# Moving four more of the first block's features from row gathers to table look-ups, with the start-up schedule, id places and slot order re-sized to match

A Trainium2 kernel in raw Bass, reviewed for correctness before it was run.

## The reference

~~~python
import numpy as np
import jax
import jax.numpy as jnp
def _softmax(x, axis=-1):
    return jax.nn.softmax(x, axis=axis)
def _gelu(x):
    return jax.nn.gelu(x, approximate=True)
def _silu(x):
    return jax.nn.silu(x)
def _sigmoid(x):
    return jax.nn.sigmoid(x)
def _layernorm(x, axis=-1, eps=1e-05):
    m = jnp.mean(x, axis=axis, keepdims=True)
    v = jnp.var(x, axis=axis, keepdims=True)
    return (x - m) / jnp.sqrt(v + eps)
def _scatter_add(tgt, idx, src, axis=0):
    return tgt.at[idx].add(src)
def _segment_sum(src, seg, n):
    return jax.ops.segment_sum(src, seg, n)
kernel_name = 'mk_dlrm_tower_d1_rec_r8_8f63c8'
def setup_inputs(seed: int=0):
    np.random.seed(seed)
    _w = jnp.asarray
    def _rec_inputs():
        import jax
        import jax.numpy as jnp
        _tk = jax.random.key(seed)
        ids = jnp.stack([jax.random.randint(jax.random.fold_in(_tk, 200 + f), (2048,), 0, v, jnp.int32) for f, v in enumerate([1250, 1000, 1250, 12500, 1250, 1000, 125000, 1000, 1250, 1000, 12500, 1250, 1250, 1250, 1250, 1250, 1250, 1000, 1250, 1250, 1000, 1250, 1000, 12500, 1000, 1000])], axis=1)
        tbl_0 = 0.05 * jax.random.normal(jax.random.fold_in(_tk, 500 + 0), (1250, 128), jnp.float32)
        tbl_1 = 0.05 * jax.random.normal(jax.random.fold_in(_tk, 500 + 1), (1000, 128), jnp.float32)
        tbl_2 = 0.05 * jax.random.normal(jax.random.fold_in(_tk, 500 + 2), (1250, 128), jnp.float32)
        tbl_3 = 0.05 * jax.random.normal(jax.random.fold_in(_tk, 500 + 3), (12500, 128), jnp.float32)
        tbl_4 = 0.05 * jax.random.normal(jax.random.fold_in(_tk, 500 + 4), (1250, 128), jnp.float32)
        tbl_5 = 0.05 * jax.random.normal(jax.random.fold_in(_tk, 500 + 5), (1000, 128), jnp.float32)
        tbl_6 = 0.05 * jax.random.normal(jax.random.fold_in(_tk, 500 + 6), (125000, 128), jnp.float32)
        tbl_7 = 0.05 * jax.random.normal(jax.random.fold_in(_tk, 500 + 7), (1000, 128), jnp.float32)
        tbl_8 = 0.05 * jax.random.normal(jax.random.fold_in(_tk, 500 + 8), (1250, 128), jnp.float32)
        tbl_9 = 0.05 * jax.random.normal(jax.random.fold_in(_tk, 500 + 9), (1000, 128), jnp.float32)
        tbl_10 = 0.05 * jax.random.normal(jax.random.fold_in(_tk, 500 + 10), (12500, 128), jnp.float32)
        tbl_11 = 0.05 * jax.random.normal(jax.random.fold_in(_tk, 500 + 11), (1250, 128), jnp.float32)
        tbl_12 = 0.05 * jax.random.normal(jax.random.fold_in(_tk, 500 + 12), (1250, 128), jnp.float32)
        tbl_13 = 0.05 * jax.random.normal(jax.random.fold_in(_tk, 500 + 13), (1250, 128), jnp.float32)
        tbl_14 = 0.05 * jax.random.normal(jax.random.fold_in(_tk, 500 + 14), (1250, 128), jnp.float32)
        tbl_15 = 0.05 * jax.random.normal(jax.random.fold_in(_tk, 500 + 15), (1250, 128), jnp.float32)
        tbl_16 = 0.05 * jax.random.normal(jax.random.fold_in(_tk, 500 + 16), (1250, 128), jnp.float32)
        tbl_17 = 0.05 * jax.random.normal(jax.random.fold_in(_tk, 500 + 17), (1000, 128), jnp.float32)
        tbl_18 = 0.05 * jax.random.normal(jax.random.fold_in(_tk, 500 + 18), (1250, 128), jnp.float32)
        tbl_19 = 0.05 * jax.random.normal(jax.random.fold_in(_tk, 500 + 19), (1250, 128), jnp.float32)
        tbl_20 = 0.05 * jax.random.normal(jax.random.fold_in(_tk, 500 + 20), (1000, 128), jnp.float32)
        tbl_21 = 0.05 * jax.random.normal(jax.random.fold_in(_tk, 500 + 21), (1250, 128), jnp.float32)
        tbl_22 = 0.05 * jax.random.normal(jax.random.fold_in(_tk, 500 + 22), (1000, 128), jnp.float32)
        tbl_23 = 0.05 * jax.random.normal(jax.random.fold_in(_tk, 500 + 23), (12500, 128), jnp.float32)
        tbl_24 = 0.05 * jax.random.normal(jax.random.fold_in(_tk, 500 + 24), (1000, 128), jnp.float32)
        tbl_25 = 0.05 * jax.random.normal(jax.random.fold_in(_tk, 500 + 25), (1000, 128), jnp.float32)
        _rk = jax.random.fold_in(_tk, 7)
        r_dense_features = -0.000520686 + 1.00062 * jax.random.normal(jax.random.fold_in(_rk, 101), (2048, 128), jnp.float32)
        W_top1 = 0.0405887 * jax.random.normal(jax.random.fold_in(_tk, 801), (607, 512), jnp.float32)
        W_top2 = 0.0441942 * jax.random.normal(jax.random.fold_in(_tk, 802), (512, 256), jnp.float32)
        W_top3 = 0.0625 * jax.random.normal(jax.random.fold_in(_tk, 803), (256, 1), jnp.float32)
        b_top1 = jnp.zeros((512,), jnp.float32)
        b_top2 = jnp.zeros((256,), jnp.float32)
        return (r_dense_features, ids, tbl_0, tbl_1, tbl_2, tbl_3, tbl_4, tbl_5, tbl_6, tbl_7, tbl_8, tbl_9, tbl_10, tbl_11, tbl_12, tbl_13, tbl_14, tbl_15, tbl_16, tbl_17, tbl_18, tbl_19, tbl_20, tbl_21, tbl_22, tbl_23, tbl_24, tbl_25, W_top1, b_top1, W_top2, b_top2, W_top3)
    r_dense_features, ids, tbl_0, tbl_1, tbl_2, tbl_3, tbl_4, tbl_5, tbl_6, tbl_7, tbl_8, tbl_9, tbl_10, tbl_11, tbl_12, tbl_13, tbl_14, tbl_15, tbl_16, tbl_17, tbl_18, tbl_19, tbl_20, tbl_21, tbl_22, tbl_23, tbl_24, tbl_25, W_top1, b_top1, W_top2, b_top2, W_top3 = _rec_inputs()
    def _L0_rec_setup():
        import jax, jax.numpy as jnp
        import numpy as np
        F = 26
        B, D = (2048, 128)
        _IU0, _IU1 = np.triu_indices(F + 1, k=1)
        _IU0 = jnp.asarray(_IU0)
        _IU1 = jnp.asarray(_IU1)
        key = jax.random.key(seed)
        k1, k2 = jax.random.split(key)
        dense_features = jax.random.normal(k1, (B, D), dtype=jnp.float32)
        sparse_features = jax.random.normal(k2, (B, F, D), dtype=jnp.float32)
        return {'dense_features': dense_features, 'sparse_features': sparse_features}
    _L0_rec_all = _L0_rec_setup()
    _L0_rec_in = {k: v for k, v in _L0_rec_all.items() if k in ()}
    del _L0_rec_all
    return {'r_dense_features': r_dense_features, 'ids': ids, 'tbl_0': tbl_0, 'tbl_1': tbl_1, 'tbl_2': tbl_2, 'tbl_3': tbl_3, 'tbl_4': tbl_4, 'tbl_5': tbl_5, 'tbl_6': tbl_6, 'tbl_7': tbl_7, 'tbl_8': tbl_8, 'tbl_9': tbl_9, 'tbl_10': tbl_10, 'tbl_11': tbl_11, 'tbl_12': tbl_12, 'tbl_13': tbl_13, 'tbl_14': tbl_14, 'tbl_15': tbl_15, 'tbl_16': tbl_16, 'tbl_17': tbl_17, 'tbl_18': tbl_18, 'tbl_19': tbl_19, 'tbl_20': tbl_20, 'tbl_21': tbl_21, 'tbl_22': tbl_22, 'tbl_23': tbl_23, 'tbl_24': tbl_24, 'tbl_25': tbl_25, 'W_top1': W_top1, 'b_top1': b_top1, 'W_top2': W_top2, 'b_top2': b_top2, 'W_top3': W_top3}
def reference(r_dense_features, ids, tbl_0, tbl_1, tbl_2, tbl_3, tbl_4, tbl_5, tbl_6, tbl_7, tbl_8, tbl_9, tbl_10, tbl_11, tbl_12, tbl_13, tbl_14, tbl_15, tbl_16, tbl_17, tbl_18, tbl_19, tbl_20, tbl_21, tbl_22, tbl_23, tbl_24, tbl_25, W_top1, b_top1, W_top2, b_top2, W_top3):
    import jax
    import jax.numpy as jnp
    def _L0_rec_ref(dense_features, sparse_features):
        import jax, jax.numpy as jnp
        import numpy as np
        F = 26
        B, D = (2048, 128)
        _IU0, _IU1 = np.triu_indices(F + 1, k=1)
        _IU0 = jnp.asarray(_IU0)
        _IU1 = jnp.asarray(_IU1)
        combined = jnp.concatenate([dense_features[:, None, :], sparse_features], axis=1)
        interactions = jnp.einsum('bfd,bgd->bfg', combined, combined)
        interactions_flat = interactions[:, _IU0, _IU1]
        return jnp.concatenate([dense_features, interactions_flat], axis=1)
    e = jnp.stack([tbl_0[ids[:, 0]], tbl_1[ids[:, 1]], tbl_2[ids[:, 2]], tbl_3[ids[:, 3]], tbl_4[ids[:, 4]], tbl_5[ids[:, 5]], tbl_6[ids[:, 6]], tbl_7[ids[:, 7]], tbl_8[ids[:, 8]], tbl_9[ids[:, 9]], tbl_10[ids[:, 10]], tbl_11[ids[:, 11]], tbl_12[ids[:, 12]], tbl_13[ids[:, 13]], tbl_14[ids[:, 14]], tbl_15[ids[:, 15]], tbl_16[ids[:, 16]], tbl_17[ids[:, 17]], tbl_18[ids[:, 18]], tbl_19[ids[:, 19]], tbl_20[ids[:, 20]], tbl_21[ids[:, 21]], tbl_22[ids[:, 22]], tbl_23[ids[:, 23]], tbl_24[ids[:, 24]], tbl_25[ids[:, 25]]], axis=1)
    z = _L0_rec_ref(r_dense_features, e)
    z = z.reshape(z.shape[0], -1)
    h = jnp.concatenate([z, r_dense_features], axis=1)
    h = jnp.maximum(h @ W_top1 + b_top1, 0.0)
    h = jnp.maximum(h @ W_top2 + b_top2, 0.0)
    y = h @ W_top3
    return y
_drawn_inputs = setup_inputs
def setup_inputs(seed=0):
    import zlib
    import numpy as np
    out = dict(_drawn_inputs(seed))
    spreads = {'b_top1': (0.0, 0.1), 'b_top2': (0.0, 0.1)}
    factors = {}
    for name, (base, spread) in spreads.items():
        noise = np.random.default_rng([zlib.crc32(name.encode()), seed]).standard_normal(out[name].shape)
        drawn = base * np.exp(spread * noise) if base else spread * noise
        out[name] = jnp.asarray(drawn.astype(out[name].dtype))
    for name, factor in factors.items():
        out[name] = (out[name] * factor).astype(out[name].dtype)
    return out
~~~

## The kernel before

This version passed the check below.

Parts that the change does not touch are left out, as marked.

~~~python
from contextlib import ExitStack
import numpy as np
import concourse.bass as bass
from concourse import mybir
F32, F32R, I32 = mybir.dt.float32, mybir.dt.float32r, mybir.dt.int32
ALU = mybir.AluOpType
RELU, ABS = mybir.ActivationFunctionType.Relu, mybir.ActivationFunctionType.Abs
P = 128
BATCH, D, FEATURES = 2048, 128, 26
TILES = BATCH // P
PER_BLOCK = 4
BLOCKS = TILES // PER_BLOCK
LAST = BLOCKS - 1
COLS = PER_BLOCK * P
PER_HALF = 2
HALF_COLS = PER_HALF * P
VECTORS = FEATURES + 1
REACH = (VECTORS - 1) // 2
PAIRS = VECTORS * REACH
H1, H2 = 512, 256
LAYER1, LAYER2 = H1 // P, H2 // P
TABLE_ROWS = [1250, 1000, 1250, 12500, 1250, 1000, 125000, 1000, 1250, 1000, 12500, 1250, 1250, 1250, 1250, 1250, 1250,
              1000, 1250, 1250, 1000, 1250, 1000, 12500, 1000, 1000]
SLOT_FEATURES = [6, 3, 10, 23, 2, 4, 8, 11, 12, 13, 14, 15, 16, 18, 19, 21, 1, 5, 7, 9, 17, 20, 0, 22, 24, 25]
SLOT_VECTORS = [0] + [f + 1 for f in SLOT_FEATURES]
GATHERED = [18, 14, 14, 14]
MOST_GATHERED = max(GATHERED)
IN_BLOCK = [FEATURES - n for n in GATHERED]
BLOCK_OF = [m for m in range(BLOCKS) for _ in range(IN_BLOCK[m])]
LOOKS = len(BLOCK_OF)
FIRST_LOOK = [sum(IN_BLOCK[:m]) for m in range(BLOCKS + 1)]
SLOT_ORDER = [list(reversed(range(8))), [4, 5, 6, 7, 0, 1, 2, 3, 8, 9, 10, 11], list(reversed(range(12))), list(range(12))]
LOOK_SLOT = [slot for order in SLOT_ORDER for slot in order]
LOOK_FEATURE = [SLOT_FEATURES[GATHERED[m] + LOOK_SLOT[s]] for s, m in enumerate(BLOCK_OF)]
ROWS_K = 125
ROWS_SPRAY = ROWS_K - ROWS_K % 16
CHUNKS = [TABLE_ROWS[f] // ROWS_K for f in LOOK_FEATURE]
TABLE_PLACES = 4
HOT_PLACES = 20
ID_PLACES = 5
LOOK_PLACES = 18
SPLIT_AHEAD = 2
AGAIN = [m > 0 and s - FIRST_LOOK[m] < TABLE_PLACES for s, m in enumerate(BLOCK_OF)]
TABLE_PLACE = []
for s, m in enumerate(BLOCK_OF):
    TABLE_PLACE.append(s if s < TABLE_PLACES else TABLE_PLACE[2 * FIRST_LOOK[m] - 1 - s if AGAIN[s] else s - TABLE_PLACES])
HIGH, LOW = range(2)
GROUPS = [[4, 4, 4, 3, 3], [4, 4, 3, 3], [4, 4, 3, 3], [4, 4, 3, 3]]
IN_QUAD = 4
QUADS = P // IN_QUAD
ROW_TILES = 2
AT_ONCE = 2
SQUARE = AT_ONCE * VECTORS
HALF_P = P // AT_ONCE
SPAN = P // IN_QUAD
LOADED = VECTORS + SPAN
PER_BANK = 8
FILLS = QUADS // PER_BANK
WRAPPED = VECTORS + REACH
F_PER_K = P // REACH
K_PAIRS = F_PER_K * REACH
K_TILES = 1 + PAIRS // K_PAIRS
PAIR_SLICES = K_TILES - 1
STORES = 2 * IN_QUAD
PAIR_LOADS = PAIR_SLICES * IN_QUAD
WEIGHT_LOADS = 7
SHORT_BANKS, LOOK_BANKS, OUT_BANKS = 3, 2, 2
ROW_COLS = {8: 0, 10: 16}
UNITS = [(m, 0, COLS) for m in range(LAST)] + [(LAST, 0, HALF_COLS), (LAST, HALF_COLS, HALF_COLS + P),
                                               (LAST, HALF_COLS + P, COLS)]
STORED = [(t, PER_HALF) for t in range(0, TILES - PER_HALF, PER_HALF)] + [(TILES - 2, 1), (TILES - 1, 1)]
OUTS = LAYER1 + LAYER2 + 1
FIRST, SECOND, THIRD = range(LAYER1), range(LAYER1, LAYER1 + LAYER2), LAYER1 + LAYER2
HALVES_AFTER = [[7, 6, 6, 5] for _ in range(LAST)]
OUTS_AFTER = [4, 6, 7, 7]
FIRST_MOVES = [6, 9, 9, 9]
PART_PAIRS = [(HIGH, HIGH), (HIGH, LOW), (LOW, HIGH)]
SPLIT_WEIGHTS = 2
SPLIT_BESIDE = 2
ACT_HOTS = [1, 2, 4, 5, 7]
LOOKS_BEFORE_TURN = 7
START_IDS_AHEAD = 5
DENSE_AFTER = 1
HIGH_PAIR = 6
def high_after(s):
    if s == HIGH_PAIR + 1:
        return []
    return [s + SPLIT_AHEAD, s + SPLIT_AHEAD + 1] if s == HIGH_PAIR else [s + SPLIT_AHEAD]
def group_slots(t, g):
    sizes = GROUPS[t // PER_BLOCK]
    first = sum(sizes[:g])
    return range(first, first + sizes[g])
def n_groups(t):
    return len(GROUPS[t // PER_BLOCK])
def groups_by(t):
    return sum(n_groups(i) for i in range(t + 1))
def evens_by(t):
    return sum((n_groups(i) + 1) // 2 for i in range(t + 1))
def odds_by(t):
    return sum(n_groups(i) // 2 for i in range(t + 1))
def turn_use(t, g):
    return groups_by(t - 1) + t * FILLS + g
def fill_use(t, b):
    return groups_by(t) + t * FILLS + b
def gathered_by(t, g):
    return sum(len(group_slots(i, g)) for i in range(t % ROW_TILES, t + 1, ROW_TILES) if g < n_groups(i))
def halves(s):
    c = CHUNKS[s]
    return [range(c // 2), range(c // 2, c)]
def splits_by(s):
    return AGAIN[:s + 1].count(False)
def loads_by(s):
    return sum(TABLE_PLACE[i] == TABLE_PLACE[s] and not AGAIN[i] for i in range(s + 1))
def look_place(s):
    m = BLOCK_OF[s]
    return (LOOK_PLACES - IN_BLOCK[m] if m % 2 == 0 else 0) + LOOK_SLOT[s]
def block_before(s):
    return next((BLOCK_OF[i] for i in reversed(range(FIRST_LOOK[BLOCK_OF[s]])) if look_place(i) == look_place(s)), None)
def chunks_before(s):
    return sum(CHUNKS[:s])
HALF_ENDS = [chunks_before(s) + part[-1] + 1 for s in range(LOOKS) for part in halves(s)]
def runs_of(s, h):
    part = halves(s)[h]
    place, n = (chunks_before(s) + part[0]) % HOT_PLACES, len(part)
    first = min(n, HOT_PLACES - place)
    return [run for run in ((part[0], first, place), (part[0] + first, n - first, 0)) if run[1]]
def by_act(half):
    s, h = divmod(half, 2)
    return h == 1 and s in ACT_HOTS
def hots_by_act(half):
    return sum(by_act(i) for i in range(half + 1))
def hots_by_dve(half):
    return half + 1 - hots_by_act(half)
def halves_beside(t, g):
    before = 2 * IN_BLOCK[0] + sum(HALVES_AFTER[i // PER_BLOCK][i % PER_BLOCK] for i in range(t - 1))
    beside = HALVES_AFTER[(t - 1) // PER_BLOCK][(t - 1) % PER_BLOCK]
    return before + 1 + (g - 1) * beside // (n_groups(t + ROW_TILES) - 2)
def free_places(half):
    if HALF_ENDS[half] <= HOT_PLACES:
        return 0
    last_read = HALF_ENDS[half] - 1 - HOT_PLACES
    return 1 + next(i for i, end in enumerate(HALF_ENDS) if last_read < end)
def look_steps(half):
    s, h = divmod(half, 2)
    part = list(halves(s)[h])
    return [("look", s, part[:2]), ("look", s, part[2:])]
def out_steps(v):
    return ([("product", v, i, k) for i in FIRST for k in range(K_TILES)]
            + [("product", v, i, k) for i in SECOND for k in range(LAYER1)] + [("third", v)])
def matmuls(step):
    return 2 * len(step[2]) if step[0] == "look" else 2
def merge(looks, outs, spread):
    at = [(spread * (i + 0.5) / len(looks), 0, i) for i in range(len(looks))]
    at += [((i + 0.5) / len(outs), 1, i) for i in range(len(outs))]
    return [(looks, outs)[which][i] for _, which, i in sorted(at)]
def work_after(t):
    m, u = divmod(t, PER_BLOCK)
    if m == LAST:
        half, one, two = out_steps(LAST), out_steps(LAST + 1), out_steps(LAST + 2)
        return [out_steps(LAST - 1)[:12], out_steps(LAST - 1)[12:-1], [],
                half[4:-1] + one[:2] + half[-1:] + one[2:-1] + two[:2] + one[-1:] + two[2:]][u]
    first = 2 * FIRST_LOOK[m + 1] + sum(HALVES_AFTER[m][:u])
    looks = [step for half in range(first, first + HALVES_AFTER[m][u]) for step in look_steps(half)]
    outs = out_steps(m - 1)[sum(OUTS_AFTER[:u]):sum(OUTS_AFTER[:u + 1])] if m > 0 else []
    if u == 0:
        return looks[:2 * SPLIT_BESIDE] + merge(looks[2 * SPLIT_BESIDE:], outs, 1.0)
    return merge(looks, outs, 0.8 if u == PER_BLOCK - 1 else 1.0)
def steps_after(t):
    ahead = [("turn", t + 1, g) for g in range(n_groups(t + 1))] if t + 1 < TILES else []
    m, u = divmod(t, PER_BLOCK)
    if m > 1 and u == 0:
        ahead = out_steps(m - 2)[-1:] + ahead
    if t == TILES - 2:
        ahead = ahead[:-1] + out_steps(LAST - 1)[-1:] + out_steps(LAST)[:4] + ahead[-1:]
    return ahead + work_after(t)
STEPS = [steps_after(t) for t in range(TILES)]
START = [step for half in range(2 * IN_BLOCK[0]) for step in look_steps(half)]
START[4 * LOOKS_BEFORE_TURN:4 * LOOKS_BEFORE_TURN] = [("turn", 0, g) for g in range(n_groups(0))]
def done_in(steps):
    ends = []
    for step in steps:
        if step[0] == "turn":
            ends.append(step)
        elif step[0] == "look" and step[2][-1] == CHUNKS[step[1]] - 1:
            ends.append(("look", step[1]))
        elif step[0] == "third":
            ends.append(("out", step[1], THIRD))
        elif step[0] == "product" and step[3] == (K_TILES if step[2] in FIRST else LAYER1) - 1:
            ends.append(("out", step[1], step[2]))
    return ends
ENDS = [done_in(steps) for steps in STEPS]
def looks_in(t):
    return [end[1] for end in ENDS[t] if end[0] == "look"]
def moves_by(t):
    return sum(len(move_parts(tile)) for tile in range(t + 1))
def move_parts(t):
    m, u = divmod(t, PER_BLOCK)
    return [(0, FIRST_MOVES[m]), (FIRST_MOVES[m], IN_BLOCK[m])] if u == 0 else [(0, IN_BLOCK[m])]
def out_number(v, i):
    return v * OUTS + i
def part_of(t):
    h = next(h for h, (first, tiles) in enumerate(STORED) if first <= t < first + tiles)
    return h, t - STORED[h][0]
def unit_parts(v):
    return [h for h, (first, _) in enumerate(STORED) if unit_of(first)[0] == v]
def unit_of(t):
    m, u = divmod(t, PER_BLOCK)
    v = next(v for v, (of, a, b) in enumerate(UNITS) if of == m and a <= u * P < b)
    return v, u - UNITS[v][1] // P
def unit_tiles(v):
    return (UNITS[v][2] - UNITS[v][1]) // P
def pair_rows():
# ... lines 213 to 217 left out
    for f in range(VECTORS):
        for k in range(1, REACH + 1):
            pair = SLOT_VECTORS[f], SLOT_VECTORS[(f + k) % VECTORS]
            rows.append(at[min(pair), max(pair)])
    return rows
def build(nc, dense, ids, ids_by_feature, tables, W1, b1, W2, b2, W3, y):
    with ExitStack() as ctx:
        def sb(name, shape, dt=F32):
            return ctx.enter_context(nc.sbuf_tensor(name, shape, dt))
        def sem(name):
            return ctx.enter_context(nc.semaphore(name))
        def bank(name):
            return ctx.enter_context(nc.psum_tensor(name, [P, 512], F32))
        all_ids = sb("all_ids", [P, TILES, MOST_GATHERED], I32)
        spread_ids = sb("spread_ids", [P, ID_PLACES, COLS], I32)
        rows = sb("rows", [P, ROW_TILES, MOST_GATHERED, D])
        whole_table, low_table, high_table = [], [], []
        for i in range(TABLE_PLACES):
            shape = [P, max(CHUNKS[s] for s in range(LOOKS) if TABLE_PLACE[s] == i), D]
            with nc.sbuf_tensor(f"whole_table{i}", shape, F32) as whole:
# ... lines 238 to 246 left out
        first_use = sb("first_use", [P, 1])
        looked_up = sb("looked_up", [P, LOOK_PLACES, COLS])
        all_combined = sb("all_combined", [P, P * VECTORS + LOADED - SQUARE])
        combined = all_combined[:, 0:P * VECTORS].rearrange("d (p v) -> d p v", v=VECTORS)
        all_dots = sb("all_dots", [P, SQUARE * PER_HALF * QUADS])
        with nc.sbuf_tensor("dense_cols", [P, 2, COLS], F32) as dense_cols:
# ... lines 253 to 255 left out
        with nc.sbuf_tensor("pairs", [P, PAIR_SLICES, COLS], F32) as pairs:
# ... lines 257 to 259 left out
        with nc.sbuf_tensor("w1_again", [P, H1], F32) as w1_again:
# ... lines 261 to 263 left out
        with nc.sbuf_tensor("w1", [P, K_TILES, H1], F32) as w1:
# ... lines 265 to 274 left out
        block_scratch = [nc.dram_tensor(f"block_scratch{i}", (P, WRAPPED, PER_HALF * QUADS), F32).ap() for i in range(2)]
        last_scratch = [nc.dram_tensor(f"last_scratch{i}", (P, WRAPPED, STORED[2 * LAST + i][1] * QUADS), F32).ap()
# ... lines 277 to 281 left out
        ids_loaded = sem("ids_loaded")
        spread_loaded = [sem(f"spread_loaded{i}") for i in range(ID_PLACES)]
        table_loaded = [sem(f"table_loaded{i}") for i in range(TABLE_PLACES)]
        table_high = sem("table_high")
# ... lines 286 to 295 left out
        row_bank_ready = sem("row_bank_ready")
        gathered = [[sem(f"gathered{i}_{g}") for g in range(max(len(of) for of in GROUPS))] for i in range(ROW_TILES)]
        dense_loaded = [sem(f"dense_loaded{i}") for i in range(2)]
        one_hot_ready = sem("one_hot_ready")
# ... lines 300 to 329 left out
        def landed(t, g):
            return gathered[t % ROW_TILES][g], 16 * gathered_by(t, g)
        def part_stored(h):
            if h < 2 * LAST:
                return scratch_stored[h % 2], STORES * 16 * (h // 2 + 1)
            return scratch_stored[2 + h - 2 * LAST], STORES * 16
        def loaded(v):
            return pairs_loaded[max(0, v - LAST + 1)], PAIR_LOADS * len(unit_parts(v)) * 16 * (v + 1 if v < LAST else 1)
        def copied(n):
            return (out_copied, n + 1) if n < LAST * OUTS else (late_copied, n + 1 - LAST * OUTS)
        def dots_of(h):
            first, tiles = STORED[h]
# ... lines 342 to 348 left out
        def scratch_of(h):
            return block_scratch[h % 2] if h < 2 * LAST else last_scratch[h - 2 * LAST]
        def store_dots(h, j):
            to, of = scratch_of(h)[j * SPAN:(j + 1) * SPAN], dots_of(h)
# ... lines 353 to 378 left out
        def _(sp):
# ... lines 380 to 384 left out
            def load_ids(s):
                i = s % ID_PLACES
                sp.dma_start(spread_ids[:, i, :], ids_by_feature[s:s + 1, :].to_broadcast([P, COLS])).then_inc(
                    spread_loaded[i], 16)
# ... lines 389 to 393 left out
            def load_ids_in_place_of(s):
                sp.wait_ge(one_hot_ready, hots_by_dve(2 * s + 1))
                if by_act(2 * s + 1):
                    sp.wait_ge(act_hot_ready, hots_by_act(2 * s + 1))
                load_ids(s + ID_PLACES)
            def load_next_table(s):
                if s + TABLE_PLACES < LOOKS and not AGAIN[s + TABLE_PLACES]:
                    sp.wait_ge(half_done, 2 * (s + 1))
                    load_table(s + TABLE_PLACES)
            def load_ahead(s):
                if s + ID_PLACES < LOOKS:
                    load_ids_in_place_of(s)
                load_next_table(s)
# ... lines 407 to 436 left out
            for s in range(TABLE_PLACES, START_IDS_AHEAD):
                load_ids(s)
            for s in range(IN_BLOCK[0]):
                load_next_table(s)
                if s + START_IDS_AHEAD < ID_PLACES:
                    load_ids(s + START_IDS_AHEAD)
                else:
                    load_ids_in_place_of(s + START_IDS_AHEAD - ID_PLACES)
                if s == DENSE_AFTER:
                    load_dense(0)
            for s in range(IN_BLOCK[0] + START_IDS_AHEAD - ID_PLACES, IN_BLOCK[0]):
                load_ids_in_place_of(s)
            load_dense(1)
            for t in range(TILES):
                m, u = divmod(t, PER_BLOCK)
                looks = looks_in(t)
                last = t == TILES - 1
                ends = [h for h, part in enumerate(STORED) if t + 1 == sum(part)]
                for h in ends:
                    store_part(h, range(IN_QUAD // 2) if last else range(IN_QUAD))
                for h in ends:
                    if h % 2 == 1 or h >= 2 * LAST:
                        load_part(h, range(IN_QUAD // 2) if last else range(IN_QUAD))
                for s in looks:
                    load_ahead(s)
                if u == PER_BLOCK - 2 and m < LAST:
                    load_part(2 * m, range(IN_QUAD))
                if t == 0:
                    load_weights()
                if u == PER_BLOCK - 2 and m > 0 and m + 1 < BLOCKS:
                    load_dense(m + 1)
            sp.wait_ge(*copied(LAST * OUTS - 1))
# ... lines 469 to 472 left out
        def _(pool):
            def gather(t, groups):
                for g in groups:
                    for slot in group_slots(t, g):
                        nc.gpsimd.indirect_dma_start(
                            rows[:, t % ROW_TILES, slot, :], None, tables[SLOT_FEATURES[slot]][:, :],
                            bass.IndirectOffsetOnAxis(ap=all_ids[:, t, slot:slot + 1], axis=0)).then_inc(gathered[t % ROW_TILES][g], 16)
            nc.gpsimd.memset(ones[:], 1.0).then_inc(ones_ready, 1)
            nc.gpsimd.memset(identity[:], 0.0).then_inc(identity_cleared, 1)
# ... lines 482 to 488 left out
            pool.wait_ge(ids_loaded, 16)
            for t in range(ROW_TILES):
                gather(t, range(n_groups(t)))
            for t in range(TILES - ROW_TILES):
                pool.wait_ge(turned_done, groups_by(t))
                gather(t + ROW_TILES, range(1))
                for g in range(1, n_groups(t + ROW_TILES) - 1):
                    if 0 < t <= LAST * PER_BLOCK:
                        pool.wait_ge(half_done, halves_beside(t, g))
                    gather(t + ROW_TILES, range(g, g + 1))
                pool.wait_ge(dots_done, (t + 1) * FILLS - 1)
                gather(t + ROW_TILES, range(n_groups(t + ROW_TILES) - 1, n_groups(t + ROW_TILES)))
        @block.tensor
        def _(pe):
            def look_up(s, chunks):
# ... lines 504 to 509 left out
                if by_act(2 * s + h):
                    pe.wait_ge(act_hot_ready, hots_by_act(2 * s + h))
                else:
                    pe.wait_ge(one_hot_ready, hots_by_dve(2 * s + h))
                for c in chunks:
# ... lines 515 to 525 left out
            def product(v, i, k):
# ... lines 527 to 530 left out
                if i in FIRST:
                    rows_k, last_k = (P if k == 0 else K_PAIRS), K_TILES - 1
                    if m < LAST:
                        if i == 0 and k == 0:
                            pe.wait_ge(weights_split, 1)
                            pe.wait_ge(inputs_split, m + 1)
                        of_parts = ([high_dense[:], low_dense[:, m % 2, :]] if k == 0 else
                                    [of[0:K_PAIRS, k - 1, :] for of in pairs_parts])
                        for weight, of in PART_PAIRS:
                            last = nc.tensor.matmul(out, w1_parts[weight][0:rows_k, k, i * P:(i + 1) * P], of_parts[of],
                                                    start=(k == 0 and weight == of), stop=(k == last_k and weight == LOW))
                    else:
                        if i == 0 and k == 0:
                            pe.wait_ge(weights_whole, 1)
                            pe.wait_ge(dense_loaded[m % 2], (m // 2 + 1) * 16)
                        if i == 0 and k == 1:
                            pe.wait_ge(*loaded(v))
                        of = dense_cols[:, m % 2, a:b] if k == 0 else pairs[0:K_PAIRS, k - 1, a:b]
                        last = nc.tensor.matmul(out, w1[0:rows_k, k, i * P:(i + 1) * P], of, start=(k == 0), stop=(k == last_k))
                else:
                    o, last_k = i - LAYER1, LAYER1 - 1
                    pe.wait_ge(*copied(out_number(v, k)))
# ... lines 553 to 565 left out
            def wait_for_use(n):
                before = n - SHORT_BANKS
                if before < 0:
                    return
                t = next(t for t in range(TILES) if before < fill_use(t, FILLS))
                if before >= fill_use(t, 0):
                    pe.wait_ge(dots_copied, t * FILLS + before - fill_use(t, 0) + 1)
                elif (before - turn_use(t, 0)) % 2 == 0:
                    pe.wait_ge(even_copied, evens_by(t - 1) + (before - turn_use(t, 0)) // 2 + 1)
                else:
                    pe.wait_ge(odd_copied, odds_by(t - 1) + (before - turn_use(t, 0)) // 2 + 1)
            def turn_group(t, g):
                wait_for_use(turn_use(t, g))
                if t == 0 and g == 0:
                    pe.wait_ge(constants_ready, 2 + len(chunk_row))
                pe.wait_ge(*landed(t, g))
                for q, slot in enumerate(group_slots(t, g)):
                    last = nc.tensor.transpose(turn_bank(t, g)[:, q * P:(q + 1) * P], rows[:, t % ROW_TILES, slot, :], identity[:])
                last.then_inc(turned_done, 1)
            def dot_tile(t):
                pe.wait_ge(even_copied, evens_by(t))
                pe.wait_ge(odd_copied, odds_by(t))
                pe.wait_ge(dense_copied, t + 1)
                pe.wait_ge(look_moved, moves_by(t))
                for b in range(FILLS):
                    wait_for_use(fill_use(t, b))
                    for q in range(PER_BANK):
                        for j in range(0, IN_QUAD, AT_ONCE):
                            at = ((b * PER_BANK + q) * IN_QUAD + j) * VECTORS
                            row = j // AT_ONCE * HALF_P
                            last = nc.tensor.matmul(fill_bank(t, b)[row:row + LOADED, q * SQUARE:(q + 1) * SQUARE],
                                                    all_combined[:, at:at + LOADED], all_combined[:, at:at + SQUARE],
                                                    start=True, stop=True)
                    last.then_inc(dots_done, 1)
            def work(steps):
                for kind, *of in steps:
                    if kind == "look":
                        look_up(*of)
                    elif kind == "product":
                        product(*of)
                    elif kind == "third":
                        third(*of)
                    else:
                        turn_group(*of)
            work(START)
            for t in range(TILES):
                dot_tile(t)
                work(STEPS[t])
        @block.scalar
        def _(act):
            def high_part(s):
                if s >= LOOKS or AGAIN[s]:
                    return
                i, c = TABLE_PLACE[s], CHUNKS[s]
                if s >= TABLE_PLACES:
                    act.wait_ge(half_done, 2 * (s - TABLE_PLACES + 1))
                act.wait_ge(table_loaded[i], loads_by(s) * 32)
                nc.scalar.copy(high_table[i][0:ROWS_K, 0:c, :], whole_table[i][0:ROWS_K, 0:c, :]).then_inc(table_high, 1)
            def make_half(half):
                s, h = divmod(half, 2)
                act.wait_ge(spread_loaded[s % ID_PLACES], (s // ID_PLACES + 1) * 16)
                if free_places(half):
                    act.wait_ge(half_done, free_places(half))
                for c in halves(s)[h]:
                    row = chunk_row[CHUNKS[s]][:, c:c + 1]
                    last = nc.scalar.activation(one_hot[:, (chunks_before(s) + c) % HOT_PLACES, :],
                                                spread_ids[:, s % ID_PLACES, :], ABS, bias=row, scale=-1.0)
                last.then_inc(act_distances, 1)
                act.wait_ge(act_distances, hots_by_act(half))
                for c, n, place in runs_of(s, h):
                    hots = one_hot[:, place:place + n, :]
                    last = nc.scalar.activation(hots, hots, RELU, bias=ones[:, 0:1], scale=-1.0)
                last.then_inc(act_hot_ready, 1)
            def copy_look(s):
                if block_before(s) is not None:
                    act.wait_ge(look_moved, moves_by(block_before(s) * PER_BLOCK + PER_BLOCK - 1))
                act.wait_ge(half_done, 2 * (s + 1))
                nc.scalar.copy(looked_up[:, look_place(s), :], look_bank[s % LOOK_BANKS][:]).then_inc(look_copied, 1)
            def wait_for_tile(t):
                if t > 0:
                    act.wait_ge(dots_done, t * FILLS)
            def move_looks(t, first, last):
                m, u = divmod(t, PER_BLOCK)
                for a, b in move_parts(t):
                    if u == 0 and not first <= a < last:
                        continue
                    s = min(range(FIRST_LOOK[m] + a, FIRST_LOOK[m] + b), key=look_place)
                    slot, place = LOOK_SLOT[s], look_place(s)
                    act.wait_ge(look_copied, FIRST_LOOK[m] + b)
                    wait_for_tile(t)
                    nc.scalar.copy(combined[:, :, 1 + GATHERED[m] + slot:1 + GATHERED[m] + slot + b - a],
                                   looked_up[:, place:place + b - a, u * P:(u + 1) * P].rearrange("d n p -> d p n")).then_inc(
                                       look_moved, 1)
            def copy_dense(t):
                m, u = divmod(t, PER_BLOCK)
                v, place = unit_of(t)
                _, a, b = UNITS[v]
                act.wait_ge(dense_loaded[m % 2], (m // 2 + 1) * 16)
                wait_for_tile(t)
                nc.scalar.copy(
                    combined[:, :, 0].rearrange("d (i j) -> d j i", j=IN_QUAD),
                    dense_cols[:, m % 2, a:b].rearrange("d (j u i) -> d u j i", j=IN_QUAD, u=unit_tiles(v))[:, place]).then_inc(
                        dense_copied, 1)
            def copy_group(t, g):
                act.wait_ge(turned_done, groups_by(t - 1) + g + 1)
                wait_for_tile(t)
                to, of = group_views(t, g)
                nc.scalar.copy(to, of).then_inc(odd_copied, 1)
            def copy_dots(t, b):
                h, place = part_of(t)
                if h > 0 and place == 0 and b == 0:
                    act.wait_ge(*part_stored(min(h - 1, 2 * LAST)))
                act.wait_ge(dots_done, t * FILLS + b + 1)
                at = place * QUADS + b * PER_BANK
                nc.scalar.copy(dots_of(h)[:, :, at:at + PER_BANK],
                               fill_bank(t, b)[:, 0:PER_BANK * SQUARE].rearrange("p (q c) -> p c q", q=PER_BANK)).then_inc(
                                   dots_copied, 1)
            def copy_out(v, i):
                if (v, i) == (0, 0):
                    act.wait_ge(weights_loaded, WEIGHT_LOADS * 16)
                act.wait_ge(out_done, out_number(v, i) + 1)
                if i == THIRD:
                    to, of = result_and_place(v)
                    nc.scalar.copy(to, of).then_inc(out_copied, 1)
                else:
                    bias, to, of = bias_and_place(v, i)
                    nc.scalar.activation(to, of, RELU, bias=bias).then_inc(out_copied, 1)
            def high_weights():
                act.wait_ge(weights_folded, 1)
                for to, of in zip(weight_parts(high_w1), weight_parts(w1)):
                    last = nc.scalar.copy(to, of)
                last.then_inc(weights_high, 1)
            def high_inputs(m):
                act.wait_ge(*loaded(m))
                for whole, high, _ in input_views(m):
                    last = nc.scalar.copy(high, whole)
                last.then_inc(inputs_high, 1)
            def copy_ends(ends):
                for kind, *of in ends:
                    if kind == "turn":
                        t, g = of
                        if g == 0 and t > PER_BLOCK and t % PER_BLOCK == 1:
                            high_inputs(t // PER_BLOCK - 1)
                        if g == 0 and t > 0:
                            move_looks(t, 0, FIRST_MOVES[t // PER_BLOCK])
                        if g % 2 == 1:
                            copy_group(t, g)
                    elif kind == "look":
                        s, = of
                        copy_look(s)
                        m = BLOCK_OF[s]
                        for ahead in high_after(s):
                            high_part(ahead)
                        if s == FIRST_MOVES[0] - 1:
                            move_looks(0, 0, FIRST_MOVES[0])
                        if s == FIRST_LOOK[m + 1] - 1:
                            move_looks(m * PER_BLOCK, FIRST_MOVES[m], IN_BLOCK[m])
                        if s + SPLIT_AHEAD in ACT_HOTS[1:]:
                            make_half(2 * (s + SPLIT_AHEAD) + 1)
                    elif of[0] < LAST:
                        copy_out(*of)
            act.wait_ge(ones_ready, 1)
# ... lines 728 to 730 left out
            high_part(1)
            make_half(2 * ACT_HOTS[0] + 1)
            start = done_in(START)
            copy_ends(start[:LOOKS_BEFORE_TURN])
            copy_dense(0)
            copy_ends(start[LOOKS_BEFORE_TURN:])
            for t in range(TILES):
                for b in range(FILLS):
# ... lines 739 to 756 left out
        def _(dve):
# ... lines 758 to 762 left out
            def make_half(half):
                s, h = divmod(half, 2)
                if h == 0:
                    dve.wait_ge(spread_loaded[s % ID_PLACES], (s // ID_PLACES + 1) * 16)
                if free_places(half):
                    dve.wait_ge(half_done, free_places(half))
                for c, n, place in runs_of(s, h):
                    last = nc.vector.tensor_tensor(
                        one_hot[:, place:place + n, :], spread_ids[:, s % ID_PLACES:s % ID_PLACES + 1, :].to_broadcast([P, n, COLS]),
                        bank_row(CHUNKS[s])[:, c:c + n].unsqueeze(2).to_broadcast([P, n, COLS]), ALU.is_equal)
                last.then_inc(one_hot_ready, 1)
                if not AGAIN[s] and (h == 0 if s < FIRST_LOOK[1] else h == 1 or by_act(half + 1)):
                    split_table(s)
            def copy_group(t, g):
# ... lines 777 to 781 left out
            def copy_out(v, i):
                dve.wait_ge(out_done, out_number(v, i) + 1)
                if i == THIRD:
                    to, of = result_and_place(v)
                    nc.vector.tensor_copy(to, of).then_inc(late_copied, 1)
                else:
                    bias, to, of = bias_and_place(v, i)
                    nc.vector.tensor_scalar(to, of, bias, 0.0, ALU.add, ALU.max).then_inc(late_copied, 1)
# ... lines 790 to 807 left out
            def make(made, count):
                for half in range(made, min(made + count, 2 * LOOKS)):
                    if not by_act(half):
                        make_half(half)
                return min(made + count, 2 * LOOKS)
            dve.wait_ge(constants_ready, 2 + len(chunk_row))
            for c, row in chunk_row.items():
                nc.vector.tensor_copy(bank_row(c), row[:]).then_inc(row_bank_ready, 1)
            dve.wait_ge(row_bank_ready, len(chunk_row))
            made = make(0, 2 * LOOKS_BEFORE_TURN + 2)
            for g in range(0, n_groups(0), 2):
                copy_group(0, g)
            made = make(made, 2 * IN_BLOCK[0] - made + 4)
            for t in range(LAST * PER_BLOCK):
                for g in range(0, n_groups(t + 1), 2):
                    copy_group(t + 1, g)
                if t > 0 and t % PER_BLOCK == 0:
                    low_inputs(t // PER_BLOCK - 1)
                made = make(made, HALVES_AFTER[t // PER_BLOCK][t % PER_BLOCK])
                if t == SPLIT_WEIGHTS - 1:
                    fold_weights()
                if t == SPLIT_WEIGHTS:
                    low_weights()
            for t in range(LAST * PER_BLOCK, TILES):
                if t + 1 < TILES:
                    for g in range(0, n_groups(t + 1), 2):
                        copy_group(t + 1, g)
                if t == LAST * PER_BLOCK:
# ... lines 836 to 841 left out
_INS = (['r_dense_features', 'ids'] + [f'tbl_{i}' for i in range(FEATURES)]
        + ['W_top1', 'b_top1', 'W_top2', 'b_top2', 'W_top3'])
def kernel(**inputs):
    import concourse.bacc as bacc
    from concourse.bass_utils import run_bass_kernel_spmd as run
    nc = bacc.Bacc("TRN2", target_bir_lowering=False, num_devices=1, dynamic_dma_scratch_size=4096)
    order = list(range(D)) + pair_rows() + list(range(D + PAIRS, D + PAIRS + D))
    arrays, args = {}, {}
    for name in _INS:
        a = np.asarray(inputs[name])
        if name == 'W_top1':
            a = a[np.array(order)]
        if name == 'ids':
            a = a[:, SLOT_FEATURES[:MOST_GATHERED]]
# ... lines 856 to 864 left out
        args[name] = nc.dram_tensor("in_" + name, a.shape, mybir.dt.from_np(a.dtype), kind="ExternalInput").ap()
    a = np.asarray(inputs['ids']).reshape(P, BLOCKS, PER_BLOCK, FEATURES).transpose(1, 3, 2, 0)
    a = np.ascontiguousarray(a[BLOCK_OF, LOOK_FEATURE].reshape(LOOKS, COLS))
    arrays["in_ids_by_feature"] = a
    by_feature = nc.dram_tensor("in_ids_by_feature", a.shape, mybir.dt.from_np(a.dtype), kind="ExternalInput").ap()
    y = nc.dram_tensor("out_y", (BATCH, 1), F32, kind="ExternalOutput").ap()
# ... lines 871 to 874 left out
~~~

## The change

The first block of four tiles gathered 18 features by indirect DMA and looked up 8 by one-hot matmul. It now gathers 14 and looks up 12, as the other blocks do. The look-up order becomes a plain zigzag over slots, so that each block starts with the four tables the block before left in SBUF. ScalarE makes two more one-hot halves, a sixth place holds spread ids, and tile 0 is transposed after nine look-ups instead of seven.

~~~diff
--- before.py
+++ after.py
@@ -22,31 +22,30 @@
 TABLE_ROWS = [1250, 1000, 1250, 12500, 1250, 1000, 125000, 1000, 1250, 1000, 12500, 1250, 1250, 1250, 1250, 1250, 1250,
               1000, 1250, 1250, 1000, 1250, 1000, 12500, 1000, 1000]
 SLOT_FEATURES = [6, 3, 10, 23, 2, 4, 8, 11, 12, 13, 14, 15, 16, 18, 19, 21, 1, 5, 7, 9, 17, 20, 0, 22, 24, 25]
 SLOT_VECTORS = [0] + [f + 1 for f in SLOT_FEATURES]
-GATHERED = [18, 14, 14, 14]
+GATHERED = [14, 14, 14, 14]
 MOST_GATHERED = max(GATHERED)
 IN_BLOCK = [FEATURES - n for n in GATHERED]
 BLOCK_OF = [m for m in range(BLOCKS) for _ in range(IN_BLOCK[m])]
 LOOKS = len(BLOCK_OF)
 FIRST_LOOK = [sum(IN_BLOCK[:m]) for m in range(BLOCKS + 1)]
-SLOT_ORDER = [list(reversed(range(8))), [4, 5, 6, 7, 0, 1, 2, 3, 8, 9, 10, 11], list(reversed(range(12))), list(range(12))]
-LOOK_SLOT = [slot for order in SLOT_ORDER for slot in order]
+LOOK_SLOT = [s - FIRST_LOOK[m] if m % 2 == 0 else FIRST_LOOK[m + 1] - 1 - s for s, m in enumerate(BLOCK_OF)]
 LOOK_FEATURE = [SLOT_FEATURES[GATHERED[m] + LOOK_SLOT[s]] for s, m in enumerate(BLOCK_OF)]
 ROWS_K = 125
 ROWS_SPRAY = ROWS_K - ROWS_K % 16
 CHUNKS = [TABLE_ROWS[f] // ROWS_K for f in LOOK_FEATURE]
 TABLE_PLACES = 4
 HOT_PLACES = 20
-ID_PLACES = 5
+ID_PLACES = 6
 LOOK_PLACES = 18
 SPLIT_AHEAD = 2
 AGAIN = [m > 0 and s - FIRST_LOOK[m] < TABLE_PLACES for s, m in enumerate(BLOCK_OF)]
 TABLE_PLACE = []
 for s, m in enumerate(BLOCK_OF):
     TABLE_PLACE.append(s if s < TABLE_PLACES else TABLE_PLACE[2 * FIRST_LOOK[m] - 1 - s if AGAIN[s] else s - TABLE_PLACES])
 HIGH, LOW = range(2)
-GROUPS = [[4, 4, 4, 3, 3], [4, 4, 3, 3], [4, 4, 3, 3], [4, 4, 3, 3]]
+GROUPS = [[4, 4, 3, 3] for _ in range(BLOCKS)]
 IN_QUAD = 4
 QUADS = P // IN_QUAD
 ROW_TILES = 2
 AT_ONCE = 2
@@ -72,17 +71,17 @@
 OUTS = LAYER1 + LAYER2 + 1
 FIRST, SECOND, THIRD = range(LAYER1), range(LAYER1, LAYER1 + LAYER2), LAYER1 + LAYER2
 HALVES_AFTER = [[7, 6, 6, 5] for _ in range(LAST)]
 OUTS_AFTER = [4, 6, 7, 7]
-FIRST_MOVES = [6, 9, 9, 9]
+FIRST_MOVES = [9, 9, 9, 9]
 PART_PAIRS = [(HIGH, HIGH), (HIGH, LOW), (LOW, HIGH)]
 SPLIT_WEIGHTS = 2
 SPLIT_BESIDE = 2
-ACT_HOTS = [1, 2, 4, 5, 7]
-LOOKS_BEFORE_TURN = 7
+ACT_HOTS = [1, 2, 4, 5, 7, 8, 10]
+LOOKS_BEFORE_TURN = 9
 START_IDS_AHEAD = 5
 DENSE_AFTER = 1
-HIGH_PAIR = 6
+HIGH_PAIR = 8
 def high_after(s):
     if s == HIGH_PAIR + 1:
         return []
     return [s + SPLIT_AHEAD, s + SPLIT_AHEAD + 1] if s == HIGH_PAIR else [s + SPLIT_AHEAD]
@@ -111,10 +110,9 @@
     return AGAIN[:s + 1].count(False)
 def loads_by(s):
     return sum(TABLE_PLACE[i] == TABLE_PLACE[s] and not AGAIN[i] for i in range(s + 1))
 def look_place(s):
-    m = BLOCK_OF[s]
-    return (LOOK_PLACES - IN_BLOCK[m] if m % 2 == 0 else 0) + LOOK_SLOT[s]
+    return BLOCK_OF[s] % 2 * (LOOK_PLACES - IN_BLOCK[0]) + LOOK_SLOT[s]
 def block_before(s):
     return next((BLOCK_OF[i] for i in reversed(range(FIRST_LOOK[BLOCK_OF[s]])) if look_place(i) == look_place(s)), None)
 def chunks_before(s):
     return sum(CHUNKS[:s])
@@ -132,10 +130,9 @@
 def hots_by_dve(half):
     return half + 1 - hots_by_act(half)
 def halves_beside(t, g):
     before = 2 * IN_BLOCK[0] + sum(HALVES_AFTER[i // PER_BLOCK][i % PER_BLOCK] for i in range(t - 1))
-    beside = HALVES_AFTER[(t - 1) // PER_BLOCK][(t - 1) % PER_BLOCK]
-    return before + 1 + (g - 1) * beside // (n_groups(t + ROW_TILES) - 2)
+    return before + 1 + (g - 1) * HALVES_AFTER[(t - 1) // PER_BLOCK][(t - 1) % PER_BLOCK] // 2
 def free_places(half):
     if HALF_ENDS[half] <= HOT_PLACES:
         return 0
     last_read = HALF_ENDS[half] - 1 - HOT_PLACES
@@ -648,9 +645,9 @@
                 m, u = divmod(t, PER_BLOCK)
                 for a, b in move_parts(t):
                     if u == 0 and not first <= a < last:
                         continue
-                    s = min(range(FIRST_LOOK[m] + a, FIRST_LOOK[m] + b), key=look_place)
+                    s = FIRST_LOOK[m] + (a if m % 2 == 0 else b - 1)
                     slot, place = LOOK_SLOT[s], look_place(s)
                     act.wait_ge(look_copied, FIRST_LOOK[m] + b)
                     wait_for_tile(t)
                     nc.scalar.copy(combined[:, :, 1 + GATHERED[m] + slot:1 + GATHERED[m] + slot + b - a],
~~~

## The check

The check is the build for the chip, then a run in the instruction-level simulator with its race detector on. The run must end, and the outputs must be finite and agree with the reference within bounds. The ways it can end:

A. it passes
B. a data race: two accesses to the same memory (SBUF, PSUM or DRAM) that nothing orders, a PSUM bank conflict among them
C. a semaphore race: a wait that different increments can meet, or an increment or clear that is not ordered with a wait and can change what the wait sees
D. deadlock or hang: instructions wait on each other for ever, whether the build finds the cycle, the simulator stops, or the run times out
E. NaN or inf turns up in an output or on the way
F. wrong values: finite, but they differ from the reference by more than the check allows
G. a read of memory that was never written or still holds another tile's data, or an access out of bounds
H. the build refuses the kernel: no space, an operand or instruction that the hardware rules do not allow, or a check of the builder such as low-precision accumulation
I. the chip stops the program with an error

## The review, before the run

**Tables and slots.** `IN_BLOCK` is 12 for each block, `LOOKS` is 48, and `FIRST_LOOK` is 0, 12, 24, 36, 48. Slots run 0..11, 11..0, 0..11, 11..0. An `AGAIN` look s takes the place of look `2 * FIRST_LOOK[m] - 1 - s`. Look 12 (slot 11) mirrors look 11 (slot 11) and look 15 mirrors look 8, so the tables match. No load intervenes, because `load_next_table(8..11)` is skipped by `AGAIN`. Look 16 reuses look 12's place after `half_done` reaches 26.

**SBUF and semaphores.** Table places need 10+10+8+8 chunks, 36 as before. `all_ids` shrinks by 256 bytes per partition and `rows` by 4096, while `spread_ids` grows by 2048. There are two fewer `gathered` semaphores and one more `spread_loaded`.

**Looked-up places.** Even blocks use 0..11 and odd blocks 6..17. Looks 12..17 take fresh places 17..12. Look 18 takes place 11 and waits for `moves_by(3)`. It ends in `ENDS[2]`, where `("turn", 3, 0)` runs `move_looks(3, ...)` earlier on the same queue, so ACT does not wait for itself. Blocks 2 and 3 repeat this.

**`move_looks`.** The lowest slot of a part is at look `a` in even blocks and `b - 1` in odd ones. Part (0, 9) of block 1 starts at look 20, slot 3, place 9, and covers slots 3..11. Part (9, 12) starts at slot 0. For tile 0, `FIRST_MOVES[0] - 1` is look 8, and `look_copied` is then 9, as waited for.

**Spread ids.** Ids 5 goes straight into the unused sixth place. Iterations 1..11 load ids 6..16 in place of looks 0..10, and the tail loop loads 17 in place of 11. Tile 0 continues with 18. No id is skipped or loaded twice. Each overwrite waits for the DVE half and, where needed, the ACT half.

**ACT one-hots.** Odd halves 3, 5, 9, 11, 15, 17 and 21 are made in that order. Half 17 needs `half_done` 14 and follows `copy_look(6)`, which guarantees 14. Half 21 needs 18 and follows `copy_look(8)`, which guarantees 18. All `ACT_HOTS` are below 12, so `split_table` still runs once per loaded table, in order. `high_after` gives 10 and 11 at look 8 and nothing at 9.

**DVE running ahead: the tightest place.** DVE goes through the first 20 halves before tile 0's group copies, then up to 28, skipping those that ACT makes. Half 19 needs 16 halves done, and PE has 18 before its turns. Half 27 needs 23 of 24. After tiles 0 to 3 the last halves made (34, 40, 46, 51) need 31, 36, 43 and 48, against 31, 37, 43 and 48 done by PE. Later tiles need 54/55, 61/61, 66/67, 71/72, 79/79, 84/85, 91/91 and 92/96. Several are exact, but none exceeds what PE finishes before the next dot tile.

**Transposes.** Tile 0 now has four groups. `turn_group(0, 3)` waits for DVE's group 0 copy, which needs only half 19. `evens_by`, `odds_by`, `groups_by` and `wait_for_use` all derive from `GROUPS`.

**Gathers.** `halves_beside` starts at 24. Tile 1 waits for 25 and 28, reached in `STEPS[0]`. The largest wait is 94 of 96. Row reuse still waits for `turned_done`.

**One-hot wrap.** Half 18 covers places 18, 19, 0 and 1. `runs_of` splits it, and its reuse waits for half 14, the last reader. No ACT half wraps.

**Numerics.** The four extra features use the same high/low split look-up as the other blocks. `ids` columns, `ids_by_feature` and `combined` columns follow the same constants.

**Least trust.** ACT's start lines are not shown. Its first one-hot half, look 1, now reads the ten-chunk row constant rather than the eight-chunk one, and this relies on a wait that covers both.

Chances: A 91%, B 2%, C 1%, D 3%, E 0.5%, F 1%, G 0.5%, H 0.5%, I 0.5%.

Forecast: A

## The result

The version read memory that it had not written, or went out of bounds.

~~~text
RuntimeError: Attempt to read data for psum tensor short_bank2 (id: 3) accessed memory that's partially uninitialized
~~~

## The repair

A later version passed the same check. Against the failing version:

~~~diff
--- before.py
+++ after.py
@@ -38,19 +38,19 @@
 HOT_PLACES = 20
 ID_PLACES = 6
 LOOK_PLACES = 18
 SPLIT_AHEAD = 2
 AGAIN = [m > 0 and s - FIRST_LOOK[m] < TABLE_PLACES for s, m in enumerate(BLOCK_OF)]
 TABLE_PLACE = []
 for s, m in enumerate(BLOCK_OF):
     TABLE_PLACE.append(s if s < TABLE_PLACES else TABLE_PLACE[2 * FIRST_LOOK[m] - 1 - s if AGAIN[s] else s - TABLE_PLACES])
 HIGH, LOW = range(2)
-GROUPS = [[4, 4, 3, 3] for _ in range(BLOCKS)]
+GROUPS = [[4, 4, 4, 2]] + [[4, 4, 3, 3] for _ in range(LAST)]
 IN_QUAD = 4
 QUADS = P // IN_QUAD
 ROW_TILES = 2
 AT_ONCE = 2
 SQUARE = AT_ONCE * VECTORS
 HALF_P = P // AT_ONCE
 SPAN = P // IN_QUAD
 LOADED = VECTORS + SPAN
 PER_BANK = 8
~~~

## Why

**The fault.** ScalarE copies more of a short bank than the dot products write, and the gap used to be covered by earlier transposes. The new `GROUPS` line shrinks one of those transposes.

**What the dots write.** In `dot_tile`, each matmul writes `fill_bank(t, b)[row:row + LOADED, q * SQUARE:(q + 1) * SQUARE]`. `LOADED` is 27 + 32 = 59, and `row` is 0 or 64. So a fill writes partitions 0–58 and 64–122, over columns 0–431 (`PER_BANK * SQUARE` is 8 × 54 = 432). Partitions 59–63 and 123–127 are never written by a fill.

**What the copy reads.** `copy_dots` reads `fill_bank(t, b)[:, 0:PER_BANK * SQUARE]`. That is all 128 partitions and 432 columns, so it includes those ten partitions.

**What covered the gap.** `turn_group` writes `turn_bank(t, g)[:, q * P:(q + 1) * P]`, all 128 partitions and 128 columns per slot. A group of four slots writes 512 columns, which covers 432. A group of three writes only 384.

**Bank rotation.** `wait_for_use` looks back `SHORT_BANKS` (3) uses, so the banks rotate as use modulo 3. The lines that pick the bank are left out, but the tool's `short_bank2` agrees with this.

- Before: tile 0 has groups 4, 4, 4, 3, 3 as uses 0–4. Banks 0, 1 and 2 each get a four-slot group first, so all are fully written.
- After: the groups are 4, 4, 3, 3 as uses 0–3. Bank 2 gets use 2, with three slots, and columns 384–511 stay unwritten.

Tile 0's fills are then uses 4–7. Fill 0 takes bank 1, which is fully written. Fill 1 is use 5, on bank 2. Its copy reads columns 384–431 of the ten partitions, 480 elements that nothing has written. That is the "partially uninitialized" read of `short_bank2`.

Nothing can fill the gap in time. The next use of bank 2 is use 8, tile 1's first group, and `wait_for_use` makes it wait for that very copy (`dots_copied` at 2).

**The repair.** Its single changed line, `GROUPS = [[4, 4, 4, 2]] + [[4, 4, 3, 3] for _ in range(LAST)]`, still moves 14 slots through four groups in block 0. Use 2 now has four slots, so bank 2 is written over all 512 columns before its first fill. Later blocks keep 4, 4, 3, 3, which is harmless because a bank once written stays written.

The line makes the read defined. It does not narrow it: `copy_dots` still reads ten partitions that no dot wrote, now holding left-over transposed rows. The expression `VECTORS + SPAN` suggests that the stores take 32 partitions from row 0 and from row 27 of each half, so these rows would never be stored. The store lines are left out. Copying only the written partitions, or clearing the banks once, would remove the dependence on group sizes (not run).

The evidence does not settle what, if anything, would have failed after this point in the version without the repair.

## On a chip

Probably no harm: the Trainium skill's page "PSUM — Partial Sum Buffer" says that PSUM keeps what the previous kernel left, that nothing resets it within a process, and that the first kernel in a fresh process reads zeros, so the copy would carry stale values or zeros into ten partitions of `all_dots` without an error. That the stores leave those partitions alone is inferred from `LOADED = VECTORS + SPAN`, as the store lines are left out, and no chip run is shown.

## The review in hindsight

The review missed the fault and gave G 0.5%. The step that stopped short, though what it states is true, is "**Transposes.** Tile 0 now has four groups", which ends with "`evens_by`, `odds_by`, `groups_by` and `wait_for_use` all derive from `GROUPS`." It treated the group list as a source of counts for semaphores. It did not check whether the size of each group mattered beyond the transposes themselves.

Nowhere did the review compare what a short bank has been written with what is read from it. The printed code was enough, with the bank rotation inferred from `wait_for_use`. `dot_tile` writes `row:row + LOADED`, 59 of each 64 partitions, while `copy_dots` reads `[:, 0:PER_BANK * SQUARE]`, every partition of 432 columns. That leaves the ten partitions to earlier transposes. Listing the first use of each of the three banks then gives 512, 512 and 384 columns, and 384 is less than 432.

The walk through semaphores, places and table order is not contradicted by the run, but it did not bear on this failure.

## What to carry to other kernels

When a shared PSUM bank is read over more partitions or columns than its current producer writes, find which earlier write covers the rest, and check that it still does after a change of sizes or order. Changing a list of group sizes can change which bank each group or fill lands on and how much of that bank has been written by then, even when every semaphore count adjusts itself. For each rotating buffer, write down the extent of each kind of read and what has been written by the first read of that kind; here the first read of bank 2, the copy of the three-slot group, is not the one that exceeds the writes.
